# Loading the second layer's weights: fewer, larger DMAs, a re-laid attention-vector operand, and an earlier place for the load stage in the schedule

A Trainium2 kernel in raw Bass, reviewed for correctness before it was run.

## The reference

~~~python
import numpy as np
import jax
import jax.numpy as jnp
def _softmax(x, axis=-1):
    return jax.nn.softmax(x, axis=axis)
def _gelu(x):
    return jax.nn.gelu(x, approximate=True)
def _silu(x):
    return jax.nn.silu(x)
def _sigmoid(x):
    return jax.nn.sigmoid(x)
def _layernorm(x, axis=-1, eps=1e-05):
    m = jnp.mean(x, axis=axis, keepdims=True)
    v = jnp.var(x, axis=axis, keepdims=True)
    return (x - m) / jnp.sqrt(v + eps)
def _scatter_add(tgt, idx, src, axis=0):
    return tgt.at[idx].add(src)
def _segment_sum(src, seg, n):
    return jax.ops.segment_sum(src, seg, n)
kernel_name = 'mk_adj_resnorm_d2_adj_r2_a765ba'
def setup_inputs(seed: int=0):
    np.random.seed(seed)
    _w = jnp.asarray
    def _rec_inputs():
        import jax
        import jax.numpy as jnp
        _gk = jax.random.key(seed)
        x = -0.0005207 + 1.001 * jax.random.normal(jax.random.fold_in(_gk, 1), (2048, 256), jnp.float32)
        _w = (1.0 + jnp.arange(2048, dtype=jnp.float32)) ** (-0.5)
        _w = _w / _w.mean()
        _pij = jnp.clip(0.00195312 * _w[:, None] * _w[None, :], 0.0, 1.0)
        _a = jax.random.uniform(jax.random.fold_in(_gk, 2), (2048, 2048)) < _pij
        adj = _a.astype(jnp.int32)
        return (x, adj)
    x, adj = _rec_inputs()
    def _L0_gnn_setup():
        import jax, jax.numpy as jnp
        import numpy as np
        HEAD_SIZE = 8
        QK_DIM = 256
        V_DIM = 256
        N = 2048
        ATT_DIM = QK_DIM // HEAD_SIZE
        SCALE = ATT_DIM ** (-0.5)
        NEG_FILL = jnp.float32(-9000000000000000.0)
        key = jax.random.key(seed)
        k1, k2, k3, k4 = jax.random.split(key, 4)
        x1 = jax.random.normal(k1, (N, QK_DIM), dtype=jnp.float32)
        x2 = jax.random.normal(k2, (N, QK_DIM), dtype=jnp.float32)
        v = jax.random.normal(k3, (N, V_DIM), dtype=jnp.float32)
        adj = jax.random.randint(k4, (N, N), 0, 2, dtype=jnp.int32)
        return {'x1': x1, 'x2': x2, 'v': v, 'adj': adj}
    _L0_gnn_all = _L0_gnn_setup()
    _L0_gnn_in = {k: v for k, v in _L0_gnn_all.items() if k in ('x2', 'v')}
    del _L0_gnn_all
    def _L1_gnn_setup():
        import jax, jax.numpy as jnp
        import numpy as np
        B, IN_F, OUT_F, H = (1024, 256, 256, 8)
        D = OUT_F // H
        key = jax.random.key(seed)
        ks = jax.random.split(key, 4)
        x = jax.random.normal(ks[0], (B, IN_F), dtype=jnp.float32)
        W_w = jax.random.normal(ks[1], (OUT_F, IN_F), dtype=jnp.float32) * (1.0 / np.sqrt(IN_F))
        W_b = jnp.zeros((OUT_F,), dtype=jnp.float32)
        a = jax.random.normal(ks[2], (2 * D, 1), dtype=jnp.float32) * 0.1
        adj = jax.random.randint(ks[3], (B, B), 0, 2, dtype=jnp.int32)
        return {'x': x, 'adj': adj, 'W_w': W_w, 'W_b': W_b, 'a': a}
    _L1_gnn_all = _L1_gnn_setup()
    _L1_gnn_in = {k: v for k, v in _L1_gnn_all.items() if k in ('W_w', 'W_b', 'a')}
    del _L1_gnn_all
    return {'x': x, 'adj': adj, 'L0_gnn_x2': _L0_gnn_in['x2'], 'L0_gnn_v': _L0_gnn_in['v'], 'L1_gnn_W_w': _L1_gnn_in['W_w'], 'L1_gnn_W_b': _L1_gnn_in['W_b'], 'L1_gnn_a': _L1_gnn_in['a']}
def reference(x, adj, L0_gnn_x2, L0_gnn_v, L1_gnn_W_w, L1_gnn_W_b, L1_gnn_a):
    import jax
    import jax.numpy as jnp
    def _L0_gnn_ref(x1, x2, v, adj):
        import jax, jax.numpy as jnp
        import numpy as np
        HEAD_SIZE = 8
        QK_DIM = 256
        V_DIM = 256
        N = 2048
        ATT_DIM = QK_DIM // HEAD_SIZE
        SCALE = ATT_DIM ** (-0.5)
        NEG_FILL = jnp.float32(-9000000000000000.0)
        n = x1.shape[0]
        q = x1.reshape(n, HEAD_SIZE, -1).transpose(1, 0, 2) * SCALE
        k = x2.reshape(n, HEAD_SIZE, -1).transpose(1, 0, 2)
        vv = v.reshape(n, HEAD_SIZE, -1).transpose(1, 0, 2)
        scores = jnp.einsum('hnd,hmd->hnm', q, k)
        scores = jnp.where(adj > 0, scores, NEG_FILL)
        attn = jax.nn.softmax(scores, axis=-1)
        out = jnp.einsum('hnm,hmd->hnd', attn, vv)
        return out.transpose(1, 0, 2).reshape(n, -1)
    def _L1_gnn_ref(x, adj, W_w, W_b, a):
        import jax, jax.numpy as jnp
        import numpy as np
        B, IN_F, OUT_F, H = (1024, 256, 256, 8)
        D = OUT_F // H
        Bn = x.shape[0]
        h = (x @ W_w.T + W_b).reshape(Bn, H, D)
        a_src, a_dst = (a[:D, 0], a[D:, 0])
        s_src = jnp.einsum('bhd,d->bh', h, a_src)
        s_dst = jnp.einsum('bhd,d->bh', h, a_dst)
        e = jax.nn.leaky_relu(s_src[:, None, :] + s_dst[None, :, :], negative_slope=0.2)
        e = jnp.where(adj[:, :, None] == 0, jnp.float32(-1000000000.0), e)
        attn = jax.nn.softmax(e, axis=1)
        h_prime = jnp.einsum('ijh,jhd->ihd', attn, h).reshape(Bn, H * D)
        return jax.nn.elu(h_prime)
    x = _layernorm(x + _L0_gnn_ref(x, L0_gnn_x2, L0_gnn_v, adj), axis=-1)
    x = _layernorm(x + _L1_gnn_ref(x, adj, L1_gnn_W_w, L1_gnn_W_b, L1_gnn_a), axis=-1)
    return x
_drawn_inputs = setup_inputs
def setup_inputs(seed=0):
    import zlib
    import numpy as np
    out = dict(_drawn_inputs(seed))
    spreads = {'L1_gnn_W_b': (0.0, 0.1)}
    factors = {}
    for name, (base, spread) in spreads.items():
        noise = np.random.default_rng([zlib.crc32(name.encode()), seed]).standard_normal(out[name].shape)
        drawn = base * np.exp(spread * noise) if base else spread * noise
        out[name] = jnp.asarray(drawn.astype(out[name].dtype))
    for name, factor in factors.items():
        out[name] = (out[name] * factor).astype(out[name].dtype)
    return out
~~~

## The kernel before

This version passed the check below.

Parts that the change does not touch are left out, as marked.

~~~python
from contextlib import ExitStack
import concourse.bass as bass
from concourse import mybir
F32 = mybir.dt.float32
BF16 = mybir.dt.bfloat16
I32 = mybir.dt.int32
I16 = mybir.dt.int16
ALU = mybir.AluOpType
ACT = mybir.ActivationFunctionType
AX_X = mybir.AxisListType.X
ts = bass.ts
P = 128
H = 8
SLOPE = 0.2
EPS = 1e-5
NEG0 = 9000000000000000.0
NEG1 = 1000000000.0
STEPS = (1 + 3 * H + 5, 1 + 5 * H + 8)
ELU_AT = 1 + 5 * H + 1
BIG = 2.0 ** 100
TINY = 1e-30
TOP = 8
RUN = 16
RING = (24, 44)
TURNED = 24
WEIGHTED = (3, 10)
PLACES_AHEAD = 64
CHUNKS = (16, 8, 6, 5, 5, 4, 4, 4, 4, 4, 3, 3, 3, 3, 3, 3)
SEGS = (16,) + (8,) * 2 + (4,) * 7 + (2,) * 6
BIG_TILE = 0
GROUPS = ((1,), (0,), (10, 11, 12, 13), (6, 7, 8, 9), (4, 5), (2, 3), (14, 15))
KEEP = (24, 0, 16, 16, 24, 24, 16)
BIG_GROUP = 1
REACH = (32, 128, 32, 32, 32, 32, 32)
RUN_ON = 10
LAND_ON = 4
TURN_ON = 7
AHEAD = 1.5
FORESIGHT = 0.1
V_FIRST = 15
LATER = {"rows": 20.0, ("weigh", 0): 20.0, ("sums", 0): 2.0, ("fill", 0): 2.0, "flags": -20.0, "evac": 5.0, ("diagonal", 0): 5.0,
# ... lines 42 to 139 left out
class Order:
    def __init__(self):
        self.stages, self.last = {}, {}
    def put(self, engine, time, rank, stage, *after, lag=0.08, holds=None, frees=None):
        after = {a for a in after if a}
        rank += LATER.get(stage[:2], LATER.get(stage[0], 0.0))
# ... lines 146 to 199 left out
def all_stages(plan):
    NG, NK, NQ = len(GROUPS), len(plan.order), plan.n_chunks
# ... lines 202 to 223 left out
    def list_stages(g):
        n, k0, rank = len(GROUPS[g]), plan.k0[g], g - AHEAD
        for k in range(k0, k0 + n):
            big = plan.order[k] == BIG_TILE
            put("SP", 0.5, rank, ("load", k), ("sign", k - 2) if k >= 2 else None, lag=5.0)
            put("ACT", 2.5, rank - 0.2, ("sign", k), ("load", k), last_rows(k - 2) if k >= 2 else None)
            for p in range(parts_of[k]):
                time = (3.0 if big else 0.66 if parts_of[k] == 4 else 1.25) + (2.5 if big else 0.0 if paired(g) else (0.8 if KEEP[g] == 16 else 1.2) if p == parts_of[k] - 1 else 0.0)
                kept_free = g and not big and p == (0 if paired(g) else parts_of[k] - 1)
                put("DVE", time, rank, ("rows", k, p, parts_of[k]), ("sign", k), ("pack", g - 1) if kept_free else None, ("check", g - 1 - (g - 1 == BIG_GROUP)) if kept_free else None)
        put("ACT", 0.4, rank - 0.2, ("count", g), ("sign", k0 + n - 1))
        put("POOL", 0.25, rank, ("filled", g), ("sign", k0 + n - 1))
# ... lines 236 to 254 left out
    def gather_stages(layer, g):
        for q in range(plan.q0[g], plan.q0[g] + plan.C[g]):
# ... lines 257 to 259 left out
            else:
                after += [("store", NK - 1), ("weigh",) + where[len(where) // 2 - 1], ("back", 1, plan.behind(q) - 1) if plan.behind(q) else None,
                          ("turn", 1, plan.behind(q, TURN_ON) - 1) if plan.behind(q, TURN_ON) else None]
            put("POOL", 1.25, 100 * layer + g, ("gather", layer, q), *after, lag=2.0 if layer else 3.1)
    def edge_stages(layer, g):
        n, rank = layer * NG + g, 100 * layer + g
# ... lines 266 to 303 left out
    def tile_stages(layer, k, rank):
        end = last_sums(layer, k)
        if layer == 0:
# ... lines 307 to 314 left out
            put("ACT", 0.45, rank - 0.3, ("evac", k), ("project", k), ("store", k - 2) if k >= 2 else None)
            put("SP", 0.5, rank - 2, ("store", k), ("evac", k), lag=2.2)
            g = plan.group_of_k(k)
            if k == plan.k0[g] + len(GROUPS[g]) - 1:
                put("POOL", 0.7, rank - 0.3, ("spread", g), ("evac", k))
        else:
            put("DVE", 0.7, rank - 0.2, ("norm_a", k), end, ("emit", k - 4) if k >= 4 else ("normed", NK - 4 + k))
            put("ACT", 0.9, rank - 0.3, ("elu", k), ("norm_a", k), ("norm_b", k - 2) if k >= 2 else None)
            put("DVE", 0.95, rank - 0.2, ("norm_b", k), ("elu", k))
            put("ACT", 1.0, rank - 0.3, ("spread_of_b", k), ("norm_b", k))
            if k % 2:
                put("ACT", 0.5, rank - 0.3, ("guess", k // 2), ("spread_of_b", k))
                put("DVE", 0.8, rank - 0.3, ("refine", k // 2), ("guess", k // 2))
            put("ACT", 0.6, rank - 0.3, ("emit", k), ("refine", k // 2), ("out", k - 2) if k >= 2 else None)
            put("SP", 0.5, rank - 2, ("out", k), ("emit", k), lag=2.2)
    put("SP", 0.0, 0.0, ("v",), lag=18.0)
    put("SP", 9.5, 0.5, ("w",), ("load", 4), lag=4.0)
    put("PE", 2.2, 0.0, ("sum_w",), ("w",), ("copy_mean", 0))
    put("ACT", 0.7, 0.0, ("copy_w",), ("sum_w",))
    put("POOL", 5.8, 0.0, ("split_b",), ("copy_w",))
    for g in range(NG):
        put("SP", 0.5 if g > 1 else 0.0, g - 1.0 if g > 1 else 0.0, ("x", g), ("load", max(plan.k0[g] + len(GROUPS[g]) - 1, 5)) if g > 1 else None, lag=5.0 if g > 1 else (10.0, 12.0)[g])
    for j in range(4):
        put("PE", 2.5 if j < 3 else 1.6, 0.0, ("mean_v", j), ("v",))
    put("ACT", 0.45, 0.0, ("copy_mean", 0), ("mean_v", 3))
    for g in range(NG):
        list_stages(g)
        gather_stages(0, g)
        edge_stages(0, g)
    for k in range(NK):
        tile_stages(0, k, plan.group_of_k(k))
    for g in range(NG):
# ... lines 347 to 369 left out
def general_pass(nc, block, x, xT, adj, kT, v, wT, w_b, a, out, sdT_dram, needed, out_stored, seen):
    N, C = x.shape
    D = C // H
    NT = N // P
    NB = N // 512
    SCALE = float(D) ** -0.5
    with ExitStack() as ctx:
        def sb(name, shape, dt=F32):
            return ctx.enter_context(nc.sbuf_tensor(name, shape, dt))
        def psum(name, shape):
            return ctx.enter_context(nc.psum_tensor(name, shape, F32))
        def sem(name):
            return ctx.enter_context(nc.semaphore(name))
# ... lines 383 to 419 left out
        S = [{n: sem(f"{n}{layer}") for n in names} for layer in range(2)]
# ... lines 421 to 431 left out
        def _(sp):
            for stored in out_stored:
                sp.wait_ge(stored, 16 * (NT // 2))
            with sp.If(seen["sp"] > 0):
# ... lines 436 to 438 left out
                sp.dma_start(wT_sb[:], wT.rearrange("(k p) c -> p k c", p=P)).then_inc(loaded, 16)
                sp.dma_start(bias_row[:], w_b.rearrange("(a c) -> a c", a=1)).then_inc(loaded, 16)
                sp.dma_start(a_b[:], a.rearrange("k b -> b k").to_broadcast([P, 2 * D])).then_inc(loaded, 16)
                sp.wait_ge(sd_copied, NT)
                sp.wait_ge(norm_ready, 1)
                sp.dma_start(sdT_dram, sdT[:]).then_inc(sd_stored, 16)
                sp.wait_ge(sd_stored, 16)
                sp.dma_start(big[:], sdT_dram.rearrange("(a h) n -> a h n", a=1).to_broadcast([P, H, N])).then_inc(layer1_loaded, 16)
                sp.wait_ge(norm_ready, 2)
                sp.dma_start(out.rearrange("(t p) c -> p t c", p=P), res[:]).then_inc(out_done, 16)
# ... lines 449 to 470 left out
        def _(pe):
            with pe.If(pe.value_load(needed, min_val=0, max_val=1) > 0):
# ... lines 473 to 476 left out
                for layer in range(2):
# ... lines 478 to 480 left out
                    if layer == 1:
                        pe.wait_ge(norm_ready, 1)
                        for t in range(NT):
# ... lines 484 to 491 left out
                            for k in range(2):
                                nc.tensor.matmul(ps_m[:, 0:C], xt_sb[:, k, :], wT_sb[:, k, :], start=(k == 0), stop=False)
                            nc.tensor.matmul(ps_m[:, 0:C], ones_row[:], bias_row[:], start=False, stop=True).then_inc(h_ready, 1)
                        for t in range(NT):
                            pe.wait_ge(hstep, 4 * (t + 1))
# ... lines 497 to 564 left out
        def _(dve):
            with dve.If(seen["dve"] > 0):
# ... lines 567 to 569 left out
                for layer in range(2):
# ... lines 571 to 573 left out
                    if layer == 1:
                        hs = Steps(dve, hstep)
                        for t in range(NT):
                            dve.wait_ge(h_copied, t + 1)
                            for k, dst in ((0, ssrc), (1, sdst)):
                                hs.wait()
                                hs.did(nc.vector.tensor_tensor(att[:].rearrange("p (h d) -> p h d", d=D), val[:, t, :].rearrange("p (h d) -> p h d", d=D),
                                                               a_b[:, k * D:(k + 1) * D].unsqueeze(1).to_broadcast([P, H, D]), ALU.mult))
                                hs.wait()
                                hs.did(nc.vector.tensor_reduce(dst[:, t, :], att[:].rearrange("p (h d) -> p h d", d=D), AX_X, ALU.add))
                    with dve.Fori(0, NT) as t:
# ... lines 585 to 590 left out
                        for h in range(H):
# ... lines 592 to 604 left out
                            st.wait()
                            nc.vector.tensor_reduce(nmax[:], score[:], AX_X, ALU.max, negate=True).then_inc(s["max_ready"], 1)
                            dve.wait_ge(s["probs_ready"], n + 2)
                            st.did(nc.vector.reciprocal(rinv[:], rsum[:]))
# ... lines 609 to 644 left out
def edge_pass(nc, block, x, adj, kv, w_nat, wT, w_b, a, out, table, needed, out_stored):
    seen = {}
    N, C = x.shape
    D = C // H
    NT = N // P
    D1 = D + 1
    CV = H * D1
    CG = CV + H
    CX = CG + H
    SCALE = float(D) ** -0.5
    plan = Plan()
    NG = len(GROUPS)
    MAXG = max(len(g) for g in GROUPS)
    MAXK = max(KEEP)
    M0 = TOP * SEGS[BIG_TILE] * 2
    with ExitStack() as ctx:
        def sb(name, shape, dt=F32):
            return ctx.enter_context(nc.sbuf_tensor(name, shape, dt))
        def psum(name, shape):
            return ctx.enter_context(nc.psum_tensor(name, shape, F32))
        def sem(name):
            return ctx.enter_context(nc.semaphore(name))
        ident = sb("e_ident", [P, P])
        identb = sb("e_identb", [P, P], BF16)
        row_no = sb("e_row_no", [P, P])
        mean_w = sb("e_mean_w", [P, P])
        below = sb("e_below", [P, P])
        edge_at = sb("e_edge_at", [P, 16])
        place_no = sb("e_place_no", [P, MAXK])
        tile_base = sb("e_tile_base", [P, NT])
        caps = sb("e_caps", [P, NT])
        part_no = sb("e_part_no", [P, 1])
        first_rows = sb("e_first_rows", [P, 1], I32)
        a_diag = sb("e_a_diag", [P, 2, 2 * H])
        w_sb = sb("e_w_sb", [P, 2, C])
        w_flat = w_sb[0:3].rearrange("p k c -> p (k c)")
        b_less = w_flat[:, 0:CX]
        b_parts = w_flat[:, CX:CX + CX // 2].bitcast(BF16)
        onesb = w_flat[:, CX + CX // 2:CX + CX // 2 + P // 2].bitcast(BF16)
        less = w_flat[:, 2 * C - 2:2 * C]
        w_ext = sb("e_w_ext", [P, 2, CX])
        b_row = sb("e_b_row", [3, CX])
        b_col = sb("e_b_col", [P, 2])
        xres = sb("e_xres", [P, NT, C])
        left = sb("e_left", [P, 2, 2, MAXG, C])
        diagonal = sb("e_diagonal", [P, 3, P])
        mean_row = sb("e_mean_row", [P, CV])
        x_sums = sb("e_x_sums", [P, 2, NT])
        x_sum = sb("e_x_sum", [P, 2])
# ... lines 694 to 740 left out
        pens = sb("e_pens", [P, plan.pens_width], BF16)
        ring = sb("e_ring", [P, RING[0], C + CV])
        ring_flat = ring[:].rearrange("p r c -> p (r c)")
        rings = [ring, ring_flat[:, 0:RING[1] * CG].rearrange("p (r c) -> p r c", c=CG)]
        v_all = ring_flat[:, RING[0] * (C + CV) - NT * CV:]
        prod = sb("e_prod", [P, 2, 2 * C])
        score = sb("e_score", [P, 2, 18, H])
# ... lines 748 to 750 left out
        weight_t = sb("e_weight_t", [P, P])
        weighted_0 = sb("e_weighted", [P, WEIGHTED[0], 2 * CV])
        left_flat = left[:].rearrange("p a b k c -> p (a b k c)")
        weighted = [weighted_0[:, i, :] for i in range(WEIGHTED[0])] + [left_flat[:, C + i * 2 * CV:C + (i + 1) * 2 * CV] for i in range(WEIGHTED[1] - WEIGHTED[0])]
        rden = sb("e_rden", [P, H])
        y = sb("e_y", [P, 4, C])
# ... lines 757 to 780 left out
        S = {}
# ... lines 782 to 846 left out
        def _(sp):
# ... lines 848 to 853 left out
                n, k0, _, _ = lens(g)
                t0 = GROUPS[g][0]
                sp.dma_start(xres[:, k0:k0 + n, :], x[t0 * P:(t0 + n) * P, :].rearrange("(t p) c -> p t c", p=P)).then_inc(x_loaded[g], 16)
            load_adj(0)
            load_adj(1)
            load_x(1)
            sp.dma_start(v_all.rearrange("p (t c) -> p t c", c=CV), kv[:, C:C + CV].rearrange("(t p) c -> p t c", p=P)).then_inc(s("v_loaded"), 16)
            load_adj(2)
            load_adj(3)
            for stage in stages:
                if stage[0] == "load" and stage[1] >= 4:
                    load_adj(stage[1])
                elif stage[0] == "w":
                    sp.wait_ge(s("cleared"), 4)
                    sp.dma_start(w_sb[:], w_nat.rearrange("(k p) c -> p k c", p=P)).then_inc(s("w_loaded"), 16)
                    for o in range(2):
                        sp.dma_start(b_col[:, o:o + 1], w_b[o * P:(o + 1) * P].rearrange("(p a) -> p a", a=1)).then_inc(s("w_loaded"), 16)
                    for k in range(2):
                        sp.dma_start(w_ext[:, k, 0:CV].rearrange("p (h e) -> p h e", e=D1)[:, :, 0:D], wT[k * P:(k + 1) * P, :].rearrange("p (h d) -> p h d", d=D)).then_inc(s("w_loaded"), 16)
                    for p in range(3):
                        sp.dma_start(b_row[p:p + 1, 0:CV].rearrange("p (h e) -> p h e", e=D1)[:, :, 0:D], w_b.rearrange("(a h d) -> a h d", a=1, d=D)).then_inc(s("w_loaded"), 16)
                    for h in range(H):
                        rows = slice(h % 4 * D, h % 4 * D + D)
                        sp.dma_start(a_diag[rows, h // 4, h:h + 1], a[D:2 * D, :]).then_inc(s("w_loaded"), 16)
                        sp.dma_start(a_diag[rows, h // 4, H + h:H + h + 1], a[0:D, :]).then_inc(s("w_loaded"), 16)
                elif stage[0] == "x" and stage[1] >= 2:
                    load_x(stage[1])
                elif stage[0] == "store":
                    k = stage[1]
                    t = plan.order[k]
                    sp.wait_ge(s("row_ready"), k + 1)
                    sp.dma_start(table[t * P:(t + 1) * P, :], hx[:, k % 2, :]).then_inc(table_stored[k % 2], 16)
                elif stage[0] == "out":
                    k = stage[1]
                    t = plan.order[k]
                    if k == NT - 1:
                        seen["sp"] = sp.value_load(needed, min_val=0, max_val=1)
                    sp.wait_ge(s("emitted"), k + 1)
                    sp.dma_start(out[t * P:(t + 1) * P, :], y_out[:, k % 2, :]).then_inc(out_stored[k % 2], 16)
        @block.gpsimd
        def _(pool):
            own = Steps(pool, s("pool_step"))
            nc.gpsimd.iota(val_codes[:, 0, :], pattern=[[1, N]], base=1, channel_multiplier=0, allow_small_or_imprecise_dtypes=True).then_inc(s("const_ready"), 1)
            own.did(nc.gpsimd.iota(first_rows[:], pattern=[[0, 1]], base=P * plan.order[0], channel_multiplier=1))
            own.did(nc.gpsimd.memset(ident[:], 0.0))
# ... lines 899 to 902 left out
            nc.gpsimd.affine_select(out=ident[:], in_=ident[:], compare_op=ALU.not_equal, fill=1.0, base=0,
                                    pattern=[[-1, P]], channel_multiplier=1).then_inc(s("const_ready"), 1)
            nc.gpsimd.iota(edge_at[:], pattern=[[P, 16]], base=0, channel_multiplier=1, allow_small_or_imprecise_dtypes=True).then_inc(s("const_ready"), 1)
            nc.gpsimd.iota(place_no[:], pattern=[[1, MAXK]], base=0, channel_multiplier=0, allow_small_or_imprecise_dtypes=True).then_inc(s("const_ready"), 1)
            nc.gpsimd.iota(row_no[:], pattern=[[1, P]], base=1, channel_multiplier=0, allow_small_or_imprecise_dtypes=True).then_inc(s("const_ready"), 1)
            nc.gpsimd.iota(sign_row[:, :, 1], pattern=[[0, NT]], base=1, channel_multiplier=1, allow_small_or_imprecise_dtypes=True).then_inc(s("const_ready"), 1)
            nc.gpsimd.iota(part_no[:], pattern=[[0, 1]], base=0, channel_multiplier=1, allow_small_or_imprecise_dtypes=True).then_inc(s("const_ready"), 1)
            for k, t in enumerate(plan.order):
                nc.gpsimd.memset(tile_base[:, k:k + 1], float(P * plan.c_first[t])).then_inc(s("const_ready"), 1)
            nc.gpsimd.indirect_dma_start(out=xres[:, 0, :], out_offset=None, in_=x, in_offset=bass.IndirectOffsetOnAxis(ap=first_rows[:], axis=0)).then_inc(x_loaded[0], 16)
            pool.wait_ge(s("const_ready"), 3)
            nc.gpsimd.tensor_copy(identb[:], ident[:]).then_inc(s("const_ready"), 1)
            nc.gpsimd.memset(kth[:], 0.0).then_inc(s("const_ready"), 1)
            nc.gpsimd.memset(mean_w[:], 1.0 / N).then_inc(s("const_ready"), 1)
            own.did(nc.gpsimd.memset(flags[:], 0.0))
            nc.gpsimd.memset(a_diag[:], 0.0).then_inc(s("cleared"), 1)
            nc.gpsimd.memset(w_ext[:, :, 0:CV], 0.0).then_inc(s("cleared"), 1)
            nc.gpsimd.memset(b_row[:, 0:CV], 0.0).then_inc(s("cleared"), 1)
            pool.wait_ge(s("cleared"), 3)
            nc.gpsimd.memset(b_row[:, 0:CV].rearrange("p (h e) -> p h e", e=D1)[:, :, D:D1], 1.0).then_inc(s("cleared"), 1)
            nc.gpsimd.memset(eps[:], EPS).then_inc(s("const_ready"), 1)
            nc.gpsimd.memset(minus_half[:], -0.5).then_inc(s("const_ready"), 1)
            for k, t in enumerate(plan.order):
                nc.gpsimd.memset(caps[:, k:k + 1], float(P * CHUNKS[t]) + 0.75).then_inc(s("const_ready"), 1)
            for stage in stages:
                if stage[0] == "gather":
                    _, layer, q = stage
                    if q >= RING[layer]:
                        pool.wait_ge(s("weighted_ready"), plan.batch_of[layer, q - RING[layer]] + 1)
                    if layer == 0:
                        pool.wait_ge(s("found"), plan.found_by(q))
# ... lines 934 to 959 left out
                elif stage[0] == "shift":
                    k = stage[1]
                    one = slice(k % 4, k % 4 + 1)
                    pool.wait_ge(s("var_ready"), k + 1)
                    at_least(pool, "normed", k - 3)
# ... lines 965 to 972 left out
                elif stage[0] == "split_b":
# ... lines 974 to 977 left out
                    for j in range(2):
                        own.did(nc.gpsimd.tensor_copy(b_parts, b_row[:]))
                        own.wait()
                        own.did(nc.gpsimd.tensor_scalar(b_less, b_parts, less[:, j:j + 1], None, ALU.mult))
                        own.wait()
                        own.did(nc.gpsimd.tensor_tensor(b_row[:], b_row[:], b_less, ALU.add))
                        own.wait()
                    nc.gpsimd.tensor_copy(b_parts, b_row[:]).then_inc(s("bias_split"), 1)
                elif stage[0] == "filled":
                    g = stage[1]
# ... lines 988 to 990 left out
                elif stage[0] == "flags":
# ... lines 992 to 997 left out
                    own.wait()
                    rels = rel[:, g % 2, 0:C_g, 0].unsqueeze(2).to_broadcast([P, C_g, H])
                    ends = rel_end[:, g % 2, 0:C_g].unsqueeze(2).to_broadcast([P, C_g, H])
                    to = [flags[:, g % 2, i, H:(C_g + 1) * H].rearrange("p (c h) -> p c h", h=H) for i in range(2)]
                    own.did(nc.gpsimd.tensor_scalar(to[0], rels, 0.0, -BIG, ALU.is_equal, ALU.mult))
# ... lines 1003 to 1027 left out
        def _(act):
            own = Steps(act, s("act_step"))
            nc.scalar.preload_act_table_set("natural_log_exp_and_others")
            for stage in stages:
# ... lines 1032 to 1043 left out
                elif stage[0] == "check":
                    g = stage[1]
                    n, k0, _, _ = lens(g)
                    K = KEEP[g]
# ... lines 1048 to 1073 left out
                elif stage[0] == "copy_pens":
                    g, i = stage[1:3]
                    CH = plan.C[g] * H
# ... lines 1077 to 1086 left out
                elif stage[0] == "copy_w":
                    act.wait_ge(s("w_summed"), 1)
                    for k in range(2):
                        nc.scalar.copy(w_ext[:, k, CV:CX], pj[:, k * 2 * H:(k + 1) * 2 * H]).then_inc(s("w_ready"), 1)
                    nc.scalar.copy(b_row[:, CV:CX], pj[0:3, 4 * H:6 * H]).then_inc(s("w_ready"), 1)
                elif stage[0] == "copy_mean":
                    act.wait_ge(s("mean_summed"), stage[1] + 1)
                    at_least(act, "sums_read", stage[1] * NT)
                    nc.scalar.activation(mean_row[:], pj[:, 0:CV], ACT.Copy, scale=(1.0, 1.0 / N)[stage[1]]).then_inc(s("mean_ready"), 1)
                elif stage[0] == "exp":
                    _, layer, g = stage
                    n = layer * NG + g
                    CH = plan.C[g] * H
# ... lines 1100 to 1149 left out
                elif stage[0] == "guess":
                    j = stage[1]
                    two = slice(j % 2 * 2, j % 2 * 2 + 2)
                    act.wait_ge(s("const_ready"), N_CONST)
                    own.did(nc.scalar.activation(log_var[:, two], squares[:, two], ACT.Ln, bias=eps[:], scale=1.0 / C))
# ... lines 1155 to 1165 left out
        def _(pe):
            for stage in stages:
                if stage[0] == "prefix":
# ... lines 1169 to 1173 left out
                    if g == BIG_GROUP + 1:
                        pe.wait_ge(s("slots_copied"), CHUNKS[BIG_TILE])
                    nc.tensor.matmul(pl[:, 0:n], below[:], signs[:, k0:k0 + n], start=True, stop=True).then_inc(s("off_summed"), 1)
                elif stage[0] == "move":
                    g = stage[1]
                    n, k0, q0, C_g = lens(g)
                    W = width(g)
# ... lines 1181 to 1183 left out
                    for c in range(C_g):
                        i = plan.tile_in_group(g, c)
                        to = pl[:, c * W:(c + 1) * W]
                        nc.tensor.matmul(to, sel(q0 + c), slot_hi[:, g % 2, i * W:(i + 1) * W], start=True, stop=False)
                        last = nc.tensor.matmul(to, sel(q0 + c), slot_lo[:, g % 2, i * W:(i + 1) * W], start=False, stop=True)
                    last.then_inc(s("list_moved"), 1)
                elif stage[0] == "move_big":
# ... lines 1191 to 1198 left out
                    bank = place_banks[c % 2]
                    nc.tensor.matmul(bank[:, 0:M0], sel(q), rank0[:], start=True, stop=True)
                    nc.tensor.matmul(bank[:, M0:2 * M0], sel(q), hi0[:], start=True, stop=False)
                    nc.tensor.matmul(bank[:, M0:2 * M0], sel(q), lo0[:], start=False, stop=True).then_inc(s("slots_moved"), 1)
                elif stage[0] == "turn_pens":
                    g, i = stage[1:3]
                    CH, X = plan.C[g] * H, REACH[g]
# ... lines 1206 to 1209 left out
                    for which in plan.pen_turns[g][i]:
                        some = flags[:, g % 2, which, :]
                        if which == 0:
                            nc.tensor.matmul(pt[0:CH, at:at + X], some[:, 0:CH], identb[:, P - X:P], start=True, stop=True)
                            at += X
                        nc.tensor.matmul(pt[0:CH, at:at + P], some[:, H:H + CH], identb[:], start=True, stop=True)
                        last = nc.tensor.matmul(pt[0:CH, at + P:at + P + X], some[:, 2 * H:2 * H + CH], identb[:, 0:X], start=True, stop=True)
                        at += P + X
                    last.then_inc(s("edges_turned"), 1)
                elif stage[0] == "turn_edges":
                    _, q, m = stage
                    pe.wait_ge(s("const_ready"), N_CONST)
                    turn_bank_free(pe, stage)
                    for j in range(m):
                        last = nc.tensor.matmul(pt[:, j * P:(j + 1) * P], sel(q + j), identb[:], start=True, stop=True)
                    last.then_inc(s("edges_turned"), 1)
                elif stage[0] == "sum_w":
                    pe.wait_ge(s("mean_ready"), 1)
                    pe.wait_ge(s("w_loaded"), 16 * (8 + 2 * H))
                    for k in range(2):
                        for o in range(2):
                            nc.tensor.matmul(pj[:, k * 2 * H:(k + 1) * 2 * H], w_sb[:, o, k * P:(k + 1) * P], a_diag[:, o, :], start=(o == 0), stop=(o == 1))
                    for o in range(2):
                        last = nc.tensor.matmul(pj[0:3, 4 * H:6 * H], b_col[:, o:o + 1].to_broadcast([P, 3]), a_diag[:, o, :], start=(o == 0), stop=(o == 1))
                    last.then_inc(s("w_summed"), 1)
                elif stage[0] == "mean_v":
                    j = stage[1]
                    if j == 0:
                        pe.wait_ge(s("const_ready"), N_CONST)
                        pe.wait_ge(s("v_loaded"), 16)
                    for t in range(j * NT // 4, (j + 1) * NT // 4):
                        last = nc.tensor.matmul(pj[:, 0:CV], mean_w[:], v_all[:, t * CV:(t + 1) * CV], start=(t == 0), stop=(t == NT - 1))
                    if j == 3:
                        last.then_inc(s("mean_summed"), 1)
                elif stage[0] == "mean_h":
                    pe.wait_ge(s("h_ready"), NT)
                    pe.wait_ge(s("columns_summed"), 1)
                    nc.tensor.matmul(pj[:, 0:CV], manyb, b_parts[:, 0:CV], start=True, stop=False)
                    for j in range(2):
                        last = nc.tensor.matmul(pj[:, 0:CV], x_sum[:, j:j + 1].to_broadcast([P, P]), w_ext[:, j, 0:CV], start=False, stop=(j == 1))
                    last.then_inc(s("mean_summed"), 1)
                elif stage[0] == "queries":
# ... lines 1252 to 1264 left out
                elif stage[0] == "turn_src":
# ... lines 1266 to 1269 left out
                    for c in range(C_g):
                        k = k0 + plan.tile_in_group(g, c)
                        last = nc.tensor.matmul(pt[:, c * 3 * H:(c + 1) * 3 * H], sel(q0 + c), upper(src_parts[:, :, k, :]), start=True, stop=True)
                    last.then_inc(s("src_turned"), 1)
                elif stage[0] == "turn":
                    _, layer, g = stage
                    n = layer * NG + g
                    CH = plan.C[g] * H
# ... lines 1278 to 1284 left out
                elif stage[0] == "back":
                    _, layer, g = stage
                    n = layer * NG + g
                    CH = plan.C[g] * H
                    pe.wait_ge(s("exp_ready"), n + 1)
                    nc.tensor.transpose(softmax[bank_of(n)][:, 0:CH], weight_t[0:CH, :], ident[0:CH, 0:CH]).then_inc(s("weight_turned"), 1)
                elif stage[0] == "fill":
# ... lines 1292 to 1295 left out
                    at_least(pe, "sums_read", n - 1)
                    nc.tensor.matmul(po[n % 2][:, 0:CV], diagonal[:, n % 3, :], mean_row[:], start=True, stop=False)
                elif stage[0] == "sums":
                    _, layer, g, i = stage
# ... lines 1300 to 1302 left out
                    for j in range(m):
# ... lines 1304 to 1313 left out
                        else:
                            pe.wait_ge(s("chosen"), q + 1)
                        last = nc.tensor.matmul(po[n % 2][:, 0:CV], selection(layer, q, 1)[:, 0, :], weighted[plan.weighed_into(b)][:, j * CV:(j + 1) * CV], start=False, stop=final)
                    if plan.reports[b]:
                        last.then_inc(s("sums_done"), 1)
# ... lines 1319 to 1341 left out
                elif stage[0] == "bad_sum":
                    pe.wait_ge(s("bad_ready"), 1)
                    pe.wait_ge(s("mean_ready"), 2)
                    nc.tensor.matmul(pj[:, 0:5 * NT], mean_w[:], bad[:].rearrange("p a t -> p (a t)"), start=True, stop=True).then_inc(s("bad_summed"), 1)
        @block.vector
        def _(dve):
# ... lines 1348 to 1352 left out
            def divide(n, k):
# ... lines 1354 to 1357 left out
                st.wait()
                v.tensor_tensor(by_head(y[:, k % 4, :]), sums[:, :, 0:D], rden[:].unsqueeze(2).to_broadcast([P, H, D]), ALU.mult).then_inc(s("sums_read"), 1)
                dve.wait_ge(s("sums_read"), n + 1)
            st.did(v.memset(score[:], 0.0))
            dve.wait_ge(s("const_ready"), 1)
            st.did(v.tensor_copy(val_codes[:, 1, :], val_codes[:, 0, :]))
            for stage in stages:
# ... lines 1365 to 1432 left out
                elif stage[0] == "place":
                    g = stage[1]
                    n, k0, _, _ = lens(g)
                    K, W = places(g), width(g)
# ... lines 1437 to 1451 left out
                elif stage[0] == "pack":
                    g = stage[1]
                    n, k0, _, _ = lens(g)
                    K, W = places(g), width(g)
# ... lines 1456 to 1469 left out
                elif stage[0] == "find":
# ... lines 1471 to 1483 left out
                    else:
                        K, W = KEEP[g], width(g)
# ... lines 1486 to 1516 left out
                elif stage[0] == "score":
# ... lines 1518 to 1545 left out
                    else:
# ... lines 1547 to 1550 left out
                        while c < C_g:
                            at = (q0 + c) % RING[1]
                            m = min(C_g - c, RING[1] - at)
                            st.did(v.tensor_tensor(score[:, n % 2, 1 + c:1 + c + m, :], src[:, q0 + c:q0 + c + m, :], rings[1][:, at:at + m, CV:CG], ALU.add))
                            c += m
                        st.wait()
                        sc = score[:, n % 2, 1:1 + C_g, :]
                        v.scalar_tensor_tensor(out=sc, in0=sc, scalar=SLOPE, in1=sc, op0=ALU.mult, op1=ALU.max).then_inc(s("scores_ready"), 1)
                elif stage[0] == "scan":
                    _, layer, g = stage
                    n = layer * NG + g
                    CH, X = plan.C[g] * H, REACH[g]
# ... lines 1563 to 1592 left out
                elif stage[0] == "weigh":
# ... lines 1594 to 1602 left out
                    if had is not None:
                        dve.wait_ge(s("sums_done"), plan.reports_by(had))
                    v.tensor_tensor(weighted[plan.weighed_into(b)][:, 0:m * CV].rearrange("p (c h d) -> p c h d", c=m, d=D1), rings[layer][:, at:at + m, lo:lo + CV].rearrange("p c (h d) -> p c h d", d=D1),
                                    softmax[bank_of(n)][:, c0 * H:(c0 + m) * H].rearrange("p (c h) -> p c h", h=H).unsqueeze(3).to_broadcast([P, m, H, D1]), ALU.mult).then_inc(s("weighted_ready"), 1)
                elif stage[0] == "norm":
                    k = stage[1]
# ... lines 1609 to 1612 left out
                elif stage[0] == "normed" and ends_layer(stage[1]):
                    k = stage[1]
                    one = slice(k % 4, k % 4 + 1)
                    dve.wait_ge(s("normed"), k)
                    dve.wait_ge(s("shift_ready"), k + 1)
# ... lines 1618 to 1630 left out
                elif stage[0] == "refine":
                    j = stage[1]
                    two = slice(j % 2 * 2, j % 2 * 2 + 2)
                    if j == NT // 2 - 1:
                        seen["dve"] = dve.value_load(needed, min_val=0, max_val=1)
# ... lines 1636 to 1643 left out
                    dve.wait_ge(s("refined"), j + 1)
                elif stage[0] == "column_sums":
                    dve.wait_ge(s("turns_copied"), turns_before["turn_norm", NT - 1] + 1)
                    dve.wait_ge(s("slots_moved"), CHUNKS[BIG_TILE])
                    st.did(v.memset(manyb, float(N)))
                    v.tensor_reduce(x_sum[:], x_sums[:], AX_X, ALU.add).then_inc(s("columns_summed"), 1)
                    st.wait()
                elif stage[0] == "needed":
                    dve.wait_ge(s("bad_summed"), 1)
                    st.did(v.tensor_reduce(bad_sum[:], pj[0:1, 0:5 * NT], AX_X, ALU.add))
                    st.wait()
                    st.did(v.tensor_scalar(needed, bad_sum[:], 0.0, None, ALU.is_gt))
                    st.wait()
    return seen
N_BELOW = 2
N_LIST = 26
N_CONST = 45
def resnorm_gnn(nc, x, xT, adj, kv, kT, v, w_nat, wT, w_b, a, out, table, sdT_dram):
    with nc.sbuf_tensor("needed", [1, 1], I32) as needed:
        with nc.semaphore("out_stored_even") as even, nc.semaphore("out_stored_odd") as odd:
            with nc.Block() as block:
                seen = edge_pass(nc, block, x, adj, kv, w_nat, wT, w_b, a, out, table, needed[:], [even, odd])
                general_pass(nc, block, x, xT, adj, kT, v, wT, w_b, a, out, sdT_dram, needed[:], [even, odd], seen)
def kernel(x, adj, L0_gnn_x2, L0_gnn_v, L1_gnn_W_w, L1_gnn_W_b, L1_gnn_a):
    import numpy as np
    import concourse.bacc as bacc
    from concourse.bass_utils import run_bass_kernel_spmd
    nc = bacc.Bacc("TRN2", target_bir_lowering=False, num_devices=1)
    x, x2, v, w = (np.asarray(t) for t in (x, L0_gnn_x2, L0_gnn_v, L1_gnn_W_w))
    by_head = v.reshape(v.shape[0], H, -1)
    kv = np.concatenate([x2, np.concatenate([by_head, np.ones_like(by_head[:, :, :1])], axis=2).reshape(v.shape[0], -1)], axis=1)
    laid_out = {
        "x": x, "xT": x.T, "adj": adj, "kv": kv, "kT": x2.T, "v": v,
        "w_nat": w, "wT": w.T, "w_b": L1_gnn_W_b, "a": L1_gnn_a,
    }
    arrays, args = {}, []
    for name, arr in laid_out.items():
        arr = np.ascontiguousarray(arr)
        arrays[f"in_{name}"] = arr
        args.append(nc.dram_tensor(f"in_{name}", arr.shape, mybir.dt.from_np(arr.dtype), kind="ExternalInput").ap())
    N, C = x.shape
    args.append(nc.dram_tensor("out_0", x.shape, F32, kind="ExternalOutput").ap())
    args.append(nc.dram_tensor("table", (N, C + 2 * H), F32, kind="Internal").ap())
    args.append(nc.dram_tensor("sdT_dram", (H, N), F32, kind="Internal").ap())
# ... lines 1688 to 1690 left out
~~~

## The change

The load of the second layer's weights and biases takes 24 small DMAs on the SP queue. The change folds them into 13 by broadcasting the bias and the attention vector inside one DMA where several copies were made, and it gives the block-diagonal operand a second view with a row step of 20 so that one DMA fills the columns of two heads. With the stage cheaper to issue, its dependency on the fifth adjacency load is dropped and its modelled cost and latency are updated, so the scheduler can place it earlier.

~~~diff
--- before.py
+++ after.py
@@ -327,9 +327,9 @@
                 put("DVE", 0.8, rank - 0.3, ("refine", k // 2), ("guess", k // 2))
             put("ACT", 0.6, rank - 0.3, ("emit", k), ("refine", k // 2), ("out", k - 2) if k >= 2 else None)
             put("SP", 0.5, rank - 2, ("out", k), ("emit", k), lag=2.2)
     put("SP", 0.0, 0.0, ("v",), lag=18.0)
-    put("SP", 9.5, 0.5, ("w",), ("load", 4), lag=4.0)
+    put("SP", 6.0, 0.5, ("w",), lag=14.0)
     put("PE", 2.2, 0.0, ("sum_w",), ("w",), ("copy_mean", 0))
     put("ACT", 0.7, 0.0, ("copy_w",), ("sum_w",))
     put("POOL", 5.8, 0.0, ("split_b",), ("copy_w",))
     for g in range(NG):
@@ -674,9 +674,11 @@
         tile_base = sb("e_tile_base", [P, NT])
         caps = sb("e_caps", [P, NT])
         part_no = sb("e_part_no", [P, 1])
         first_rows = sb("e_first_rows", [P, 1], I32)
-        a_diag = sb("e_a_diag", [P, 2, 2 * H])
+        a_spread = sb("e_a_diag", [P, 2 * DIAG_STEP])
+        a_diag = a_spread[:, 0:4 * H].rearrange("p (o c) -> p o c", o=2)
+        a_places = a_spread[:].rearrange("p (o x) -> p o x", x=DIAG_STEP)
         w_sb = sb("e_w_sb", [P, 2, C])
         w_flat = w_sb[0:3].rearrange("p k c -> p (k c)")
         b_less = w_flat[:, 0:CX]
         b_parts = w_flat[:, CX:CX + CX // 2].bitcast(BF16)
@@ -865,18 +867,15 @@
                     load_adj(stage[1])
                 elif stage[0] == "w":
                     sp.wait_ge(s("cleared"), 4)
                     sp.dma_start(w_sb[:], w_nat.rearrange("(k p) c -> p k c", p=P)).then_inc(s("w_loaded"), 16)
-                    for o in range(2):
-                        sp.dma_start(b_col[:, o:o + 1], w_b[o * P:(o + 1) * P].rearrange("(p a) -> p a", a=1)).then_inc(s("w_loaded"), 16)
+                    sp.dma_start(b_col[:].unsqueeze(2), w_b.rearrange("(o p a) -> p o a", p=P, a=1), allow_slow_non_contiguous=True).then_inc(s("w_loaded"), 16)
                     for k in range(2):
                         sp.dma_start(w_ext[:, k, 0:CV].rearrange("p (h e) -> p h e", e=D1)[:, :, 0:D], wT[k * P:(k + 1) * P, :].rearrange("p (h d) -> p h d", d=D)).then_inc(s("w_loaded"), 16)
-                    for p in range(3):
-                        sp.dma_start(b_row[p:p + 1, 0:CV].rearrange("p (h e) -> p h e", e=D1)[:, :, 0:D], w_b.rearrange("(a h d) -> a h d", a=1, d=D)).then_inc(s("w_loaded"), 16)
-                    for h in range(H):
-                        rows = slice(h % 4 * D, h % 4 * D + D)
-                        sp.dma_start(a_diag[rows, h // 4, h:h + 1], a[D:2 * D, :]).then_inc(s("w_loaded"), 16)
-                        sp.dma_start(a_diag[rows, h // 4, H + h:H + h + 1], a[0:D, :]).then_inc(s("w_loaded"), 16)
+                    sp.dma_start(b_row[:, 0:CV].rearrange("p (h e) -> p h e", e=D1)[:, :, 0:D], w_b.rearrange("(a h d) -> a h d", a=1, d=D).to_broadcast([3, H, D])).then_inc(s("w_loaded"), 16)
+                    for i in range(4):
+                        for j in range(2):
+                            sp.dma_start(a_places[i * D:(i + 1) * D, :, j * H + i:j * H + i + 1], a[(1 - j) * D:(2 - j) * D, :].unsqueeze(1).to_broadcast([D, 2, 1]), allow_slow_non_contiguous=True).then_inc(s("w_loaded"), 16)
                 elif stage[0] == "x" and stage[1] >= 2:
                     load_x(stage[1])
                 elif stage[0] == "store":
                     k = stage[1]
@@ -914,9 +913,9 @@
             nc.gpsimd.tensor_copy(identb[:], ident[:]).then_inc(s("const_ready"), 1)
             nc.gpsimd.memset(kth[:], 0.0).then_inc(s("const_ready"), 1)
             nc.gpsimd.memset(mean_w[:], 1.0 / N).then_inc(s("const_ready"), 1)
             own.did(nc.gpsimd.memset(flags[:], 0.0))
-            nc.gpsimd.memset(a_diag[:], 0.0).then_inc(s("cleared"), 1)
+            nc.gpsimd.memset(a_spread[:], 0.0).then_inc(s("cleared"), 1)
             nc.gpsimd.memset(w_ext[:, :, 0:CV], 0.0).then_inc(s("cleared"), 1)
             nc.gpsimd.memset(b_row[:, 0:CV], 0.0).then_inc(s("cleared"), 1)
             pool.wait_ge(s("cleared"), 3)
             nc.gpsimd.memset(b_row[:, 0:CV].rearrange("p (h e) -> p h e", e=D1)[:, :, D:D1], 1.0).then_inc(s("cleared"), 1)
@@ -1224,9 +1223,9 @@
                         last = nc.tensor.matmul(pt[:, j * P:(j + 1) * P], sel(q + j), identb[:], start=True, stop=True)
                     last.then_inc(s("edges_turned"), 1)
                 elif stage[0] == "sum_w":
                     pe.wait_ge(s("mean_ready"), 1)
-                    pe.wait_ge(s("w_loaded"), 16 * (8 + 2 * H))
+                    pe.wait_ge(s("w_loaded"), 16 * N_W)
                     for k in range(2):
                         for o in range(2):
                             nc.tensor.matmul(pj[:, k * 2 * H:(k + 1) * 2 * H], w_sb[:, o, k * P:(k + 1) * P], a_diag[:, o, :], start=(o == 0), stop=(o == 1))
                     for o in range(2):
@@ -1655,8 +1654,10 @@
                     st.did(v.tensor_scalar(needed, bad_sum[:], 0.0, None, ALU.is_gt))
                     st.wait()
     return seen
 N_BELOW = 2
+N_W = 13
+DIAG_STEP = 20
 N_LIST = 26
 N_CONST = 45
 def resnorm_gnn(nc, x, xT, adj, kv, kT, v, w_nat, wT, w_b, a, out, table, sdT_dram):
     with nc.sbuf_tensor("needed", [1, 1], I32) as needed:
~~~

## The check

The check is the build for the chip, then a run in the instruction-level simulator with its race detector on. The run must end, and the outputs must be finite and agree with the reference within bounds. The ways it can end:

A. it passes
B. a data race: two accesses to the same memory (SBUF, PSUM or DRAM) that nothing orders, a PSUM bank conflict among them
C. a semaphore race: a wait that different increments can meet, or an increment or clear that is not ordered with a wait and can change what the wait sees
D. deadlock or hang: instructions wait on each other for ever, whether the build finds the cycle, the simulator stops, or the run times out
E. NaN or inf turns up in an output or on the way
F. wrong values: finite, but they differ from the reference by more than the check allows
G. a read of memory that was never written or still holds another tile's data, or an access out of bounds
H. the build refuses the kernel: no space, an operand or instruction that the hardware rules do not allow, or a check of the builder such as low-precision accumulation
I. the chip stops the program with an error

## The review, before the run

**Layout of the diagonal operand.** `a_diag[p, o, c]` is `a_spread[p, 16*o + c]`, and `a_places[p, o, x]` is `a_spread[p, 20*o + x]`.
- The DMA for (i, j) writes flat columns `8j + i` and `20 + 8j + i`.
- The second equals `16 + (8j + 4 + i)`, which is `a_diag[:, 1, 8j + 4 + i]`. Heads i and i+4 therefore both land on rows `i*D:(i+1)*D`, as the old `h % 4` and `h // 4` did.
- j = 0 takes `a[D:2*D]` into columns h, and j = 1 takes `a[0:D]` into columns H+h, the same halves as before.
- The largest column is 20 + 8 + 3 = 31, inside the 32 that `a_diag` covers. Every other column is zero from `memset(a_spread[:], 0.0)`.

**Bias loads.** `"(o p a) -> p o a"` with p = 128 gives `b_col[p, o] = w_b[128*o + p]`, as before. The `b_row` source is [1, 8, 32] broadcast to [3, 8, 32], matching the destination slice `[:, :, 0:D]`. The ones column at D is not touched.

**Semaphore counts.** `w_loaded` gets 1 (w_sb) + 1 (b_col) + 2 (w_ext) + 1 (b_row) + 8 (a_places) = 13 DMAs. The wait is `16 * N_W` = 208, which is the full total, so no partial completion can meet it. The old total was 24 = 8 + 2H. No other wait on `w_loaded` is visible; a hidden one with the old number would hang.

**Clears against loads.** `cleared` still receives four increments, and SP waits for 4 before any of these DMAs. The memset now covers all 40 columns, including every byte that the DMAs write.

**Concurrent DMAs.** The j = 0 and j = 1 DMAs on one row block write {i, 20+i} and {8+i, 28+i}. They are disjoint bytes whose spans interleave. Only a detector that works on bounding ranges would object.

**Reuse of w_sb and b_row.** PE waits for all loads. `w_summed` orders ACT's `copy_w` after the matmuls that read `w_sb`. The visible part of `split_b`, scheduled after `copy_w`, overwrites the first three partitions of `w_sb` and reads `b_row`; its opening waits are elided and unchanged.

**The earlier stage.** Without `("load", 4)`, the model may put `w` before loads 2 and 3, while the code always issues `load_adj(2)` and `load_adj(3)` first.
- Those loads depend on signs 0 and 1 on ACT. Both are ready within roughly the first ten modelled microseconds.
- `copy_w` cannot come before `copy_mean`, which follows v's lag of 18 and the four `mean_v` stages. ACT therefore does the signs first, and no cycle forms.
- `cleared` comes from the Pool preamble, whose visible waits are only on Pool's own increments.

**PSUM.** `sum_w` still waits for `mean_ready` before it overwrites `pj`. `mean_h` comes after `h_ready`, far later. Moving `sum_w` earlier removes no guard, and bank waits such as `turn_bank_free` take the stage as argument.

**Build.** `a_spread` costs 160 bytes per partition against 128. SBUF is clearly tight, since `weighted` spills into `left` and `b_parts` lives in `w_sb`, but the ring slot is 2080 bytes, so a slack under 32 bytes would be unlucky. The [32, 2, 1] and [128, 2, 1] patterns have no contiguous run longer than one element, and they carry `allow_slow_non_contiguous=True`. The Trainium skill's "DMA: Bandwidth & Descriptors" treats such runs as slow (one descriptor per element), not illegal, and it lets a source repeat. Dim 0 is the partition in every SBUF-side pattern, and the later dims stay inside the row.

**Numerics.** The same values reach the same matmuls, so nothing changes.

Least trusted: the eight strided `a_places` DMAs, for the builder's pattern rules and the interleaved spans; after them, the reordered stages whose guards are not shown.

A 82%, B 4%, C 1%, D 4%, E 1%, F 2%, G 1%, H 5%, I 0%.

Forecast: A.

## The result

The version passed the check. It also gave the right result on a Trainium2 chip.

## Which parts matter

Each of these was run through the same check:

- the change without its part at lines 869 to 878 (from `for o in range(2):`) of the kernel before: failed with a semaphore race ("SemaphoreRace: PE (I-2269) waits for semaphore $140 e_w_loaded >= 208, which can be met by SP (I-61) (incremented it to 16), SP (I-62) (incremented it to 32), SP (I-63) (incremented it to 48), SP (I-64) (incremented it to 64), SP (I-65) (incremented it to 80), SP (I-66) (incremented it to 96), SP (I-67) (incremented it to 112), SP (I-68) (incremented it to 128), SP (I-69) (incremented it to 144), SP (I-70) (incremented it to 160), SP (I-71) (incremented it to 176), SP (I-72) (incremented it to 192), SP (I-73) (incremented it to 208) and also by SP (I-72)")
- the change without its part at lines 918 to 918 (from `nc.gpsimd.memset(a_diag[:], 0.0).then_inc(s("cleared"), 1)`) of the kernel before: passed the check
- the change without its part at lines 1228 to 1228 (from `pe.wait_ge(s("w_loaded"), 16 * (8 + 2 * H))`) of the kernel before: deadlocked ("DeadlockException: Deadlock detected! / simulate(): machine quiescent with 42 timeline(s) still parked — deadlock: /   core 0 I-1247: parked on SemWait { wait: SyncWait { sync_type: semaphore, id: 175, ant_name: Some("e_w_summed"), wait_mode: sem_ge_imm, wait_value: Some(1), wait_reg: None }, receive_overhead_ns: 8 }")

## Why

**The wait equals the whole total.** SP's `w` stage issues one DMA for `w_sb`, one for `b_col`, two for `w_ext`, one for `b_row` and eight (4 × 2) for `a_places`. That is 13 increments of 16, or 208, and PE asks for `pe.wait_ge(s("w_loaded"), 16 * N_W)` with `N_W = 13`. Nothing can be missing when the wait is met.

Two runs decide this point.
- With the old loads kept (1 + 2 + 2 + 3 + 16 = 24 DMAs, 384) and the new wait of 208, the detector reported a semaphore race. Thirteen of 24 completions can meet the wait, and they need not be the thirteen that the code issues first.
- With the new loads kept and the old wait, PE's `sum_w` asks for 384 while SP gives only 208. In PE's code that wait stands before the matmuls and before `last.then_inc(s("w_summed"), 1)`, so the increment is never reached. The printed report shows a timeline parked on `e_w_summed` for value 1, which is what `act.wait_ge(s("w_summed"), 1)` in `copy_w` asks. This is a shortage of increments, not a cycle.

**The step of 20.** `a_diag` places block o at flat column `16 * o`, and `a_places` places row o at `20 * o`. Column `j * H + i` of the second row is therefore flat `20 + 8j + i`, which is `a_diag[:, 1, 8j + 4 + i]`, the column of head i + 4. One DMA thus serves heads i and i + 4 on the same 32 partitions. A `DIAG_STEP` of 16 would put the second copy at head i's column and give wrong sums without any race (not run).

**Clears before loads.** SP waits for `cleared` to reach 4 before the first weight DMA, and all four increments come from Pool's memsets. The DMAs reach at most column 31, and `sum_w` reads only `a_diag`, columns 0 to 31. The widened `memset(a_spread[:], 0.0)` is therefore not what correctness rests on: the version that clears only `a_diag` passed. Columns 32 to 39 are not written by the DMAs and not read by `sum_w`.

**Repeated elements are in sources only.** `to_broadcast([3, H, D])` and `to_broadcast([D, 2, 1])` repeat the source. Each destination element is named once, and the j = 0 and j = 1 DMAs write {i, 20 + i} and {8 + i, 28 + i}, which are disjoint. The detector accepted the interleaved spans.

**The earlier place.** The `w` stage itself waits only for Pool's preamble. PE holds `sum_w` behind `mean_ready` before it writes `pj`, and `split_b` follows `copy_w` in the plan, after the matmuls that read `w_sb`. Dropping `("load", 4)` removes a modelled order and no semaphore wait.

**What is not settled.** The new `put` line was not run apart from the rest, so its effect on the order is seen only through the whole change passing. Whether `allow_slow_non_contiguous=True` is needed was not run, and neither was the new view with another width.

## On a chip

The version gave the right result on a Trainium2 chip, but how many runs that was is not shown. The Trainium skill's page "DMA: Bandwidth & Descriptors" says that an intermediate semaphore value does not tell which bytes have landed and that DMAs sharing a semaphore can fill each other's count, so on a chip a wait for less than the full 208 would not show that every load had landed.

## The review in hindsight

The forecast was right. The deciding step was the count: "1 (w_sb) + 1 (b_col) + 2 (w_ext) + 1 (b_row) + 8 (a_places) = 13 DMAs", set against the wait of 208 as the full total. The two failing runs confirm that this number had to move together with the loads, in either direction. The column arithmetic, `20 + 8j + i` against `16 + 8j + 4 + i`, closed the other main risk, and the worry over interleaved spans was answered by the detector's silence.

One step was weaker than it looked. The earlier stage was cleared partly by an estimate, "Both are ready within roughly the first ten modelled microseconds", a modelled time from which ACT's order was inferred; the stage order itself is not printed. The code facts in the review, that `w` waits for `cleared` from Pool's preamble and that `load_adj(2)` and `load_adj(3)` are issued before the stage loop, do not rule out a cycle by themselves: ACT must also do signs 0 and 1 before `copy_w`. The passing run shows that no deadlock formed.

The clear was listed as covering "every byte that the DMAs write", which is true. The review did not add that clearing 32 columns would also do, since its own largest column was 31. The run without that part showed it.

## What to carry to other kernels

When DMAs that share a semaphore are merged or split, recount every increment and move the wait in the same change: with several of the DMAs in flight, a wait below the total can be met by other DMAs than the ones meant, and a wait above the total never ends. When a second view with another row step is laid over an operand, write both index formulas as flat columns and compare them, with the largest column checked against the range that is cleared and read. A repeated element belongs in a DMA's source, never in its destination.
